# A change to a kernel

A Trainium2 kernel in Tile for eight cores. Each change is traced through the code before it is run; then its result is given, and at the end why.

## The inputs

From the reference program:

~~~python
kernel_name = 'mk_flamingo_gated_d1_seqx_r8_a0ae12'
~~~

The reference program's inputs, by name, type and shape, before any split over the cores:

~~~text
x: bfloat16 [16, 64, 256]
ctx_2048: bfloat16 [16, 64, 256]
g_xattn: bfloat16 [1]
g_ffn: bfloat16 [1]
L0_xattn_Wq: bfloat16 [64, 64]
L0_xattn_bq: bfloat16 [64]
L0_xattn_Wk: bfloat16 [64, 64]
L0_xattn_bk: bfloat16 [64]
L0_xattn_Wv: bfloat16 [64, 64]
L0_xattn_bv: bfloat16 [64]
L0_xattn_Wo: bfloat16 [64, 64]
L0_xattn_bo: bfloat16 [64]
L0_ffn_w_gating: bfloat16 [2, 256, 1024]
L0_ffn_w_linear: bfloat16 [1024, 256]
~~~

## The kernel

This version passes the check below.

~~~python
from contextlib import ExitStack
from itertools import zip_longest
import ml_dtypes
import numpy as np
from concourse import bass, mybir
ALL = ("core_a", "core_b", "hbm")
ACT = mybir.ActivationFunctionType
OP = mybir.AluOpType
BF = mybir.dt.bfloat16
F32 = mybir.dt.float32
U32 = mybir.dt.uint32
U16 = mybir.dt.uint16
def input_shard_spec():
    return {
        "x": (ALL, None, None),
        "ctx_2048": (ALL, None, None),
        "L0_ffn_w_gating": (None, None, ALL),
        "L0_ffn_w_linear": (ALL, None),
    }
def _tables():
    d, t = 4, 256
    theta = 1.0 / 10000.0 ** (np.arange(0, d, 2, dtype=np.float32) / d)
    idx = np.arange(t, dtype=np.float32)[:, None] * theta[None, :]
    idx2 = np.concatenate([idx, idx], -1)
    cos = np.ones((8, t), np.float32)
    sin = np.zeros((8, t), np.float32)
    cos[:4] = np.cos(idx2).T
    sin[:4] = np.sin(idx2).T
    cos, sin = np.tile(cos, (16, 1)), np.tile(sin, (16, 1))
    eye = np.eye(128, dtype=np.float32)
    rot = np.zeros((128, 128), np.float32)
    pair = np.tile(np.eye(128, 64, dtype=np.float32), (1, 2))
    for o in range(128):
        if o % 8 in (0, 1):
            rot[o + 2, o] = -1.0
        elif o % 8 in (2, 3):
            rot[o - 2, o] = 1.0
    block = np.kron(np.eye(2, dtype=np.float32), np.ones((64, 64), np.float32))
    mask = np.zeros((128, 4), np.float32)
    for p in range(128):
        mask[p, (p // 8) % 4] = 1.0
    rot = np.tile(rot[:, 0:64], (1, 2))
    return np.concatenate([pair, rot, block, mask], 1), np.concatenate([cos, sin], 1), eye
def kernel(tc, ins, outs):
    nc = tc.nc
    V, S, G, PE, Y = nc.vector, nc.scalar, nc.gpsimd, nc.tensor, nc.sync
    ta, tb, te = (nc.inline_tensor(t.astype(ml_dtypes.bfloat16), name="tab_%d" % i) for i, t in enumerate(_tables()))
    out = outs[0]
    with tc.tile_pool(name="sb", bufs=1) as sb, tc.tile_pool(name="sp", bufs=4) as spool, \
            tc.tile_pool(name="ps", bufs=1, space=bass.MemoryType.PSUM) as ps:
        def sbt(shape, dt, name):
            return sb.tile(shape, dt, name=name)
        def pst(shape, tag, dt=F32, bufs=None):
            return ps.tile(shape, dt, name="p" + tag, tag=tag, **({"bufs": bufs} if bufs else {}))
        def twice(ap):
            return ap.unsqueeze(1).to_broadcast([ap.shape[0], 2, ap.shape[1]])
        xt = sbt([128, 256], BF, "xt")
        ct = sbt([128, 256], BF, "ct")
        ca = sbt([128, 388], BF, "ca")
        cs = sbt([128, 512], BF, "cs")
        w = {n: sbt([64, 128], BF, "w" + n) for n in "qkvo"}
        ce = sbt([128, 128], BF, "ce")
        bcol = sbt([64, 2], BF, "bcol")
        bov = sbt([64, 1], BF, "bov")
        bv = sbt([128, 64], BF, "bv")
        gt = sbt([128, 2], BF, "gt")
        mine = sbt([128, 768], BF, "mine")
        every = sbt([128, 8, 768], BF, "every")
        def load_w(eng, n):
            return eng.dma_start(out=w[n][:].rearrange("p (a c) -> p a c", a=2), in_=twice(ins["L0_xattn_W" + n][:, :]))
        def load_b(j, n):
            return G.dma_start(out=bcol[:, j:j + 1], in_=ins["L0_xattn_b" + n][:].unsqueeze(1))
        idle = sbt([128, 256], BF, "idle")
        full1 = sbt([128, 1], BF, "full1")
        half = sbt([64, 1], F32, "half")
        eps = sbt([128, 1], F32, "eps")
        wt = {n: sbt([128, 2, 128], BF, "wt" + n) for n in "kqv"}
        vm = sbt([128, 2, 2, 8, 9], BF, "vm")
        wot, at = sbt([128, 64], BF, "wot"), sbt([128, 2, 256], BF, "at")
        xq = sbt([128, 2, 2, 256], BF, "xq")
        with tc.manual_schedule():
            Y.dma_start(out=xt[:], in_=ins["x"][:, :, :].rearrange("b c t -> (b c) t"))
            early = [load_w(G, "k")]
            S.preload_act_table_set("natural_log_exp_and_others")
            Y.dma_start(out=ca[:], in_=ta[:, :])
            early += [load_b(0, "k"), load_b(1, "q")]
            Y.dma_start(out=ct[:], in_=ins["ctx_2048"][:, :, :].rearrange("b c t -> (b c) t"))
            load_w(Y, "q")
            Y.dma_start(out=cs[:], in_=tb[:, :])
            Y.dma_start(out=ce[:], in_=te[:, :])
            load_w(Y, "v")
            early.append(G.dma_start(out=bv[:], in_=ins["L0_xattn_bv"][:].partition_broadcast(128)))
            Y.dma_start(out=mine[:, 0:512].rearrange("p (a h) -> p a h", a=4),
                        in_=ins["L0_ffn_w_gating"][:, :, :].rearrange("g (k p) h -> p (g k) h", p=128))
            Y.dma_start(out=mine[:, 512:768], in_=ins["L0_ffn_w_linear"][:, :])
            load_w(Y, "o")
            early.append(G.dma_start(out=gt[:, 0:1], in_=ins["g_xattn"][:].partition_broadcast(128)))
            early.append(G.dma_start(out=gt[:, 1:2], in_=ins["g_ffn"][:].partition_broadcast(128)))
            early.append(G.dma_start(out=bov[:], in_=ins["L0_xattn_bo"][:].unsqueeze(1)))
            V.memset(idle[:], 0.0)
            V.memset(full1[:], 1.0)
            V.memset(eps[:], 1e-5)
            V.memset(half[:], -0.5)
            for n in "qv":
                V.memset(wt[n][:], 0.0)
            V.memset(wot[64:128], 0.0)
            V.memset(at[64:128], 0.0)
            V.memset(xq[64:128], 0.0)
            V.memset(vm[:, :, :, :, 8:9], 1.0)
        eye, pair, rot, block, mask = ce[:], ca[0:64, 0:128], ca[0:64, 128:256], ca[:, 256:384], ca[:, 384:388]
        cos, sin = cs[:, 0:256], cs[:, 256:512]
        def split(y, m, src, rows, n, nm, wide=False, last=V):
            e = sbt([rows, n], U16, "qe" + nm)
            bits = src.bitcast(U16)
            if wide:
                bits = bits.rearrange("p (n i) -> p n i", i=2)[:, :, 1]
            return [
                lambda: V.tensor_scalar(out=e[:], in0=bits, scalar1=0x7F80, scalar2=0x0040,
                                        op0=OP.bitwise_and, op1=OP.bitwise_or),
                lambda: V.tensor_scalar(out=m, in0=e[:].bitcast(BF), scalar1=-16.0, scalar2=-0.375,
                                        op0=OP.mult, op1=OP.min)
            ] + [lambda c=c: last.tensor_tensor(out=y[:, c], in0=src[:, c], in1=m[:, c], op=OP.subtract)
                 for c in ((slice(0, n // 2), slice(n // 2, n)) if wide else (slice(0, n),))]
        def quant(dst, src, rows, n, nm, last=V):
            m = sbt([rows, n], BF, "qm" + nm)
            y = sbt([rows, n], BF, "qy" + nm)
            return split(y[:], m[:], src, rows, n, nm, last=last) + [
                lambda: last.tensor_tensor(out=dst, in0=y[:], in1=m[:], op=OP.add)]
        def run(*lists):
            for steps in zip_longest(*lists):
                for step in steps:
                    if step:
                        step()
        class Norm:
            def __init__(self, rows, nm):
                self.rows = rows
                self.st, self.mv, self.ln, self.rs = (
                    sbt([rows, n], F32, t + nm) for t, n in (("st", 6), ("mv", 2), ("ln", 1), ("rs", 1)))
            def stats(self, src):
                V.bn_stats(out=self.st[:], in_=src)
                V.bn_aggr(out=self.mv[:], in_=self.st[:])
            def scale_pool(self):
                V.tensor_scalar(out=self.ln[:], in0=self.mv[:, 1:2], scalar1=1e-5, scalar2=None, op0=OP.add)
                G.tensor_tensor(out=self.rs[:], in0=self.ln[:], in1=half[:], op=OP.pow)
            def scale(self):
                S.activation(out=self.ln[:], in_=self.mv[:, 1:2], func=ACT.Ln, bias=eps[0:self.rows])
                S.activation(out=self.rs[:], in_=self.ln[:], func=ACT.Exp, scale=-0.5)
            def apply(self, dst, src):
                V.tensor_scalar(out=dst, in0=src, scalar1=self.mv[:, 0:1], scalar2=self.rs[:],
                                op0=OP.subtract, op1=OP.mult)
        order = ExitStack()
        order.enter_context(tc.manual_schedule(
            engines={mybir.EngineType.PE, mybir.EngineType.DVE, mybir.EngineType.Activation, mybir.EngineType.Pool}))
        xn = sbt([128, 256], BF, "xn")
        n1 = Norm(128, "1")
        def turned(nm, mats, tag):
            p = ps.tile([128, len(mats), 2, 64], F32, name="pt" + nm, tag=tag, **({"bufs": 2} if tag == "s" else {}))
            for i, mat in enumerate(mats):
                PE.matmul(p[:, i], lhsT=w[nm][:], rhs=mat, start=True, stop=True)
            return p
        def blocks(nm, p):
            for a in range(2):
                rows = slice(64 * a, 64 * a + 64)
                S.copy(out=wt[nm][rows, 0:p.shape[1], rows], in_=p[rows, :, a, :])
        def project(nm, src, tags):
            p = [pst([128, 256], tag) for tag in tags]
            for u in range(2):
                PE.matmul(p[u][:], lhsT=wt[nm][:, u, :], rhs=src, start=True, stop=True)
            return p
        n1.stats(xt[:])
        pb = pst([128, 2, 2], "m")
        ptk = turned("k", (rot, pair), "s")
        n1.scale()
        V.tensor_tensor(out=wt["k"][:], in0=ptk[:].rearrange("p i a c -> p i (a c)"),
                        in1=block.unsqueeze(1).to_broadcast([128, 2, 128]), op=OP.mult)
        n1.apply(xn[:], xt[:])
        ptq = turned("q", (rot, pair), "s")
        pk = project("k", ct[:], "ab")
        for i, mat in enumerate((rot, pair)):
            PE.matmul(pb[:, i], lhsT=mat, rhs=bcol[:], start=True, stop=True)
        blocks("q", ptq)
        maskf = sbt([128, 4], F32, "maskf")
        S.copy(out=maskf[:], in_=mask)
        bias = sbt([128, 4], F32, "bias")
        V.tensor_copy(out=bias[:], in_=pb[:].rearrange("p i n -> p (i n)"))
        ra, rb, rp = ({n: sbt([128, 256], BF, t + n) for n in "kq"} for t in ("ra", "rb", "rp"))
        km = [sbt([128, 256], BF, "km%d" % j) for j in range(4)]
        def masked(j):
            V.tensor_scalar(out=km[j][:], in0=rp["k"][:], scalar1=maskf[:, j:j + 1], scalar2=None, op0=OP.mult)
        pq = project("q", xn[:], "om")
        pairs = list(zip("kq", (pk, pq), range(2)))
        for n, p, i in pairs:
            S.activation(out=ra[n][:], in_=p[1][:], func=ACT.Identity, bias=bias[:, 2 + i:3 + i])
            V.scalar_tensor_tensor(out=rb[n][:], in0=p[0][:], scalar=bias[:, i:i + 1], in1=sin, op0=OP.add, op1=OP.mult)
        for n, p, i in pairs:
            V.tensor_tensor(out=ra[n][:], in0=ra[n][:], in1=cos, op=OP.mult)
        for n, p, i in pairs:
            V.tensor_tensor(out=rp[n][:], in0=ra[n][:], in1=rb[n][:], op=OP.add)
        masked(0)
        kr, qr = rp["k"], rp["q"]
        px = {}
        def kept_x(b):
            px[b] = pst([64, 256], "ao"[b])
            PE.matmul(px[b][:], lhsT=eye[:, 64 * b:64 * b + 64], rhs=xt[:], start=True, stop=False)
        ptv = turned("v", (pair,), "m")
        blocks("v", ptv)
        def scores(b, j):
            s = pst([128, 2, 2, 256], "s", bufs=2)
            for kt in range(2):
                for u in range(2):
                    g = 2 * b + u
                    rows = slice(32 * g, 32 * g + 32)
                    PE.matmul(s[:, u, kt, :], lhsT=km[j][rows, 128 * kt:128 * kt + 128], rhs=qr[rows, :],
                              start=True, stop=True, tile_position=(32 * g, 0))
            return s
        def exps(s):
            pt = spool.tile([128, 2, 2, 256], BF, name="pt")
            S.activation(out=pt[:], in_=s[:], func=ACT.Exp, scale=float(1 / np.sqrt(8.0)))
            return pt
        def values(pt, b, j):
            for u in range(2):
                h = 4 * u + j
                for qt in range(2):
                    for kt in range(2):
                        PE.matmul(po[b][:, qt, h, :], lhsT=pt[:, u, kt, 128 * qt:128 * qt + 128],
                                  rhs=vm[:, b, kt, h, :], start=(kt == 0), stop=(kt == 1))
        steps = [(b, j) for b in range(2) for j in range(4)]
        queue = [scores(*steps[0])]
        masked(1)
        queue.append(scores(*steps[1]))
        pv = pst([128, 2, 2, 64], "m")
        for kt in range(2):
            PE.matmul(pv[:, kt], lhsT=ct[:, 128 * kt:128 * kt + 128], rhs=wt["v"][:, 0, :], start=True, stop=True)
        pw = pst([64, 64], "o")
        PE.matmul(pw[:], lhsT=w["o"][:, 0:64], rhs=pair[:, 0:64], start=True, stop=True)
        masked(2)
        masked(3)
        mineq = sbt([128, 768], BF, "mineq")
        wq = quant(mineq[:], mine[:], 128, 768, "w")
        run(wq[:2])
        for kt in range(2):
            V.tensor_tensor(out=vm[:, :, kt, :, 0:8], in0=pv[:, kt].rearrange("p b (h d) -> p b h d", d=8),
                            in1=bv[:].rearrange("p (h d) -> p h d", d=8).unsqueeze(1).to_broadcast([128, 2, 8, 8]),
                            op=OP.add)
        V.tensor_copy(out=wot[0:64], in_=pw[:])
        run(wq[2:])
        po = [pst([128, 2, 8, 9], tag) for tag in "ob"]
        kept_x(0)
        tg = sbt([128, 2], F32, "tg")
        S.activation(out=tg[:], in_=gt[:], func=ACT.Exp, scale=2.0)
        with tc.collective(replica_groups=[list(range(8))], shared_outs=[every[:]], sems=1) as cc:
            for s in cc.barrier_signals:
                for e in early:
                    tc.add_manual_dep(s, e.ins.name, mybir.DependencyInfo(
                        mybir.DependencyClass.NoSync, mybir.DependencyReason.DATA), reason="loads first")
            (recv,) = cc.sems
            inc = cc.remote_dma_broadcast_einops(every[:], mineq[:], remote_sem=recv, repeat="R p f -> S p R f")
            cc.wait_inc(recv, inc, acquire=[every[:]])
        V.tensor_scalar(out=tg[:], in0=tg[:], scalar1=1.0, scalar2=None, op0=OP.add)
        V.reciprocal(out=tg[:], in_=tg[:])
        V.tensor_scalar(out=tg[:], in0=tg[:], scalar1=-2.0, scalar2=1.0, op0=OP.mult, op1=OP.add)
        bot = sbt([64, 1], F32, "bot")
        V.tensor_scalar(out=bot[:], in0=bov[:], scalar1=tg[0:64, 0:1], scalar2=None, op0=OP.mult)
        full = sbt([64, 2, 8, 256], BF, "full")
        x1 = sbt([64, 2, 256], F32, "x1")
        xqt = sbt([128, 2, 2, 64], BF, "xqt")
        on = sbt([128, 2, 2, 8, 8], BF, "on")
        xn2 = sbt([64, 2, 256], F32, "xn2")
        n2 = [Norm(64, "2%d" % b) for b in range(2)]
        act = sbt([128, 2, 8, 64], BF, "act")
        res = sbt([64, 2, 256], BF, "res")
        rz = sbt([128, 2, 2, 8], F32, "rz")
        def divide(b, po=po):
            return [
                lambda: V.reciprocal(out=rz[:, b].unsqueeze(3), in_=po[b][:, :, :, 8:9]),
                lambda: V.scalar_tensor_tensor(
                    out=on[:, b], in0=po[b][:, :, :, 0:8], scalar=tg[:, 0:1],
                    in1=rz[:, b].unsqueeze(3).to_broadcast([128, 2, 8, 8]), op0=OP.mult, op1=OP.mult)]
        def turn(b):
            p = pst([64, 2, 128], "m", BF)
            for qt in range(2):
                PE.transpose(p[:, qt, :], on[:, b, qt].rearrange("p h d -> p (h d)"), eye)
            return lambda copy=V.tensor_copy: copy(out=at[0:64, b], in_=p[:].rearrange("p q t -> p (q t)"))
        def rounded(b):
            return split(xq[0:64, b, 0], xq[0:64, b, 1], xn2[:, b], 64, 256, "x%d" % b, wide=True)
        def residual(b):
            S.activation(out=x1[:, b], in_=px[b][:], func=ACT.Identity, bias=bot[:])
        def turn2(b):
            p = pst([128, 2, 64], "m")
            for kt in range(2):
                for i in range(2):
                    PE.matmul(p[:, kt, :], lhsT=xq[:, b, i, 128 * kt:128 * kt + 128], rhs=eye[:, 0:64],
                              start=(i == 0), stop=(i == 1))
            return p
        def ffn1(b, dst, lo, hi):
            for g in range(2):
                for r in range(lo, hi):
                    for kt in range(2):
                        PE.matmul(dst[g][:, r - lo, :], lhsT=every[:, r, (2 * g + kt) * 128:(2 * g + kt + 1) * 128],
                                  rhs=xqt[:, b, kt], start=(kt == 0), stop=(kt == 1))
        def gelu(b, src, lo, n, nm=""):
            ge, li = (sbt([128, 64 * n], BF, "%s%d%d" % (t + nm, b, lo)) for t in ("ge", "li"))
            gate, lin = (t.rearrange("p r n -> p (r n)") for t in src)
            S.activation(out=ge[:], in_=gate, func=ACT.Gelu_apprx_tanh)
            S.copy(out=li[:], in_=lin)
            return ge[:], li[:]
        def product(b, pair, lo, n, nm="", last=V):
            pr = sbt([128, 64 * n], BF, "pr%s%d%d" % (nm, b, lo))
            args = pr[:], 128, 64 * n, "a%s%d%d" % (nm, b, lo)
            return [lambda: V.tensor_tensor(out=pr[:], in0=pair[0], in1=pair[1], op=OP.mult)] + quant(
                act[:, b, lo:lo + n].rearrange("p r n -> p (r n)"), *args, last=last)
        def ffn2(b, pf):
            n = 256 // len(pf)
            for c in range(2):
                for i, p in enumerate(pf):
                    for r in range(4 * c, 4 * c + 4):
                        PE.matmul(p[:], lhsT=act[:, b, r, :], rhs=every[:, r, 512 + n * i:512 + n * i + n],
                                  start=(r == 0), stop=(r == 7))
        def final(b, pf):
            n = 256 // len(pf)
            for i, p in enumerate(pf):
                cols = slice(n * i, n * i + n)
                V.scalar_tensor_tensor(out=res[:, b, cols], in0=p[:], scalar=tg[0:64, 1:2], in1=x1[:, b, cols],
                                       op0=OP.mult, op1=OP.add)
        def again(pf0):
            po2 = pst([128, 2, 2, 8, 9], "o")
            po = [po2[:, b] for b in range(2)]
            scale = float(1 / np.sqrt(8.0))
            for b in range(2):
                for h in range(8):
                    g, j = 2 * b + h // 4, h % 4
                    rows = slice(32 * g, 32 * g + 32)
                    for qt in range(2):
                        s = pst([128, 256], "s", bufs=2)
                        PE.matmul(s[:], lhsT=qr[rows, 128 * qt:128 * qt + 128], rhs=km[j][rows, :],
                                  start=True, stop=True, tile_position=(32 * g, 0))
                        mx = spool.tile([128, 1], F32, name="mx")
                        V.tensor_reduce(out=mx[:], in_=s[:], axis=mybir.AxisListType.X, op=OP.max)
                        V.tensor_scalar(out=mx[:], in0=mx[:], scalar1=-scale, scalar2=None, op0=OP.mult)
                        pt = spool.tile([128, 256], BF, name="pta")
                        S.activation(out=pt[:], in_=s[:], func=ACT.Exp, scale=scale, bias=mx[:])
                        p = pst([128, 2, 128], "a", BF)
                        for kt in range(2):
                            PE.transpose(p[:, kt, :], pt[:, 128 * kt:128 * kt + 128], eye)
                        pk = spool.tile([128, 2, 128], BF, name="pka")
                        V.tensor_copy(out=pk[:], in_=p[:])
                        for kt in range(2):
                            PE.matmul(po[b][:, qt, h, :], lhsT=pk[:, kt, :], rhs=vm[:, b, kt, h, :],
                                      start=(kt == 0), stop=(kt == 1))
            for b in range(2):
                run(divide(b, po))
                turn(b)()
                px = pst([64, 256], "a")
                PE.matmul(px[:], lhsT=eye[:, 64 * b:64 * b + 64], rhs=xt[:], start=True, stop=False)
                PE.matmul(px[:], lhsT=wot[:], rhs=at[:, b], start=False, stop=True)
                n2[b].stats(px[:])
                n2[b].scale()
                n2[b].apply(xn2[:, b], px[:])
                V.tensor_scalar(out=x1[:, b], in0=px[:], scalar1=bot[:], scalar2=None, op0=OP.add)
                run(split(xq[0:64, b, 0], xq[0:64, b, 1], xn2[:, b], 64, 256, "z%d" % b, wide=True))
                p = turn2(b)
                V.tensor_copy(out=xqt[:, b], in_=p[:])
                for c in range(2):
                    f = pst([128, 2, 4, 64], "s", bufs=2)
                    f = [f[:, g] for g in range(2)]
                    ffn1(b, f, 4 * c, 4 * c + 4)
                    run(product(b, gelu(b, f, 4 * c, 4, "z"), 4 * c, 4, "z"))
            ffn2(0, pf0)
        for i in range(8):
            pt = exps(queue[i])
            if i + 2 < 8:
                queue.append(scores(*steps[i + 2]))
            if i == 5:
                turn(0)()
            values(pt, *steps[i])
            if i == 3:
                run(divide(0))
            if i == 5:
                PE.matmul(px[0][:], lhsT=wot[:], rhs=at[:, 0], start=False, stop=True)
                n2[0].stats(px[0][:])
        kept_x(1)
        dm = pst([128, 2, 2, 256], "s", bufs=2)
        def warm(n, m=0):
            for k in n * [256] + m * [64]:
                PE.matmul(dm[:, 0, 0, 0:k], lhsT=idle[:, 0:128], rhs=idle[:, 0:k], start=True, stop=True)
        run(divide(1), [n2[0].scale_pool])
        kept = sbt([128, 32], F32, "kept")
        good = sbt([128, 32], BF, "good")
        rzf = rz[:].rearrange("p b q h -> p (b q h)")
        G.tensor_scalar(out=kept[:], in0=rzf, scalar1=1e-30, scalar2=1e30, op0=OP.max, op1=OP.min)
        G.tensor_tensor(out=kept[:], in0=kept[:], in1=rzf, op=OP.subtract)
        G.tensor_scalar(out=good[:], in0=kept[:], scalar1=0.0, scalar2=None, op0=OP.is_equal)
        warm(2, 2)
        n2[0].apply(xn2[:, 0], px[0][:])
        turn(1)(S.copy)
        residual(0)
        q0 = rounded(0)
        warm(2, 1)
        PE.matmul(px[1][:], lhsT=wot[:], rhs=at[:, 1], start=False, stop=True)
        warm(3, 2)
        run(q0[:2], [None, lambda: V.bn_stats(out=n2[1].st[:], in_=px[1][:])])
        run(q0[2:3])
        V.bn_aggr(out=n2[1].mv[:], in_=n2[1].st[:])
        run(q0[3:])
        p = turn2(0)
        warm(2)
        n2[1].scale()
        S.copy(out=xqt[:, 0], in_=p[:])
        S.preload_act_table_set("gelu_apprx_tanh_and_others")
        n2[1].apply(xn2[:, 1], px[1][:])
        f0 = [ps.tile([128, 2, 4, 64], F32, name="f0%d" % c, tag="sa"[c], **({"bufs": 2} if c == 0 else {})) for c in range(2)]
        f0 = [[t[:, g] for g in range(2)] for t in f0]
        for c in range(2):
            ffn1(0, f0[c], 4 * c, 4 * c + 4)
        warm(2)
        g0 = [gelu(0, f0[0], 0, 4)]
        run(rounded(1))
        p = turn2(1)
        warm(3)
        S.copy(out=xqt[:, 1], in_=p[:])
        g0.append(gelu(0, f0[1], 4, 4))
        a = [product(0, g0[c], 4 * c, 4, last=(G, V)[c]) for c in range(2)]
        f1 = [[pst([128, 4, 64], t, bufs=2 if t == "s" else None) for t in tags] for tags in ("bm", "sa")]
        g1 = []
        for c in range(2):
            ffn1(1, f1[c], 4 * c, 4 * c + 4)
            g1.append(gelu(1, f1[c], 4 * c, 4))
        residual(1)
        c = [product(1, g1[i], 4 * i, 4) for i in range(2)]
        run(a[0] + a[1][:2])
        run(c[0][:2], a[1][2:4])
        run([c[1][0], c[0][2], c[1][1], a[1][4], c[0][3], c[1][2], c[0][4], c[1][3], c[1][4]])
        pg = pst([1, 32], "s", bufs=2)
        PE.matmul(pg[:], lhsT=full1[:], rhs=good[:], start=True, stop=True)
        each, total = sbt([1, 32], F32, "each"), sbt([1, 1], F32, "total")
        flag = sbt([1, 1], mybir.dt.int32, "flag")
        S.activation(out=each[:], in_=pg[:], func=ACT.Copy, accum_out=total[:])
        S.copy(out=flag[:], in_=total[:])
        pf0 = [pst([64, 256], "b")]
        ffn2(0, pf0)
        count = nc.values_load(flag[:], engines=(mybir.EngineType.PE, mybir.EngineType.DVE, mybir.EngineType.Activation),
                               min_val=0, max_val=4096)
        def finish():
            pf1 = [pst([64, 128], tag) for tag in "mo"]
            ffn2(1, pf1)
            final(0, pf0)
            final(1, pf1)
        with tc.If(count >= 4096, preferred_fallthrough_block=True) as safe:
            finish()
        with safe.Else():
            again(pf0)
            finish()
        order.close()
        with tc.collective(replica_groups=[list(range(8))], shared_outs=[full[:]], sems=3) as cc:
            for sem, b, rows in zip(cc.sems, (0, 1, 1), (slice(0, 64), slice(0, 32), slice(32, 64))):
                inc = cc.remote_dma_broadcast_einops(full[rows, b], res[rows, b], remote_sem=sem, repeat="R p f -> S p R f")
                cc.wait_inc(sem, inc, acquire=[full[rows, b]])
                eng = S if rows.start else Y
                eng.dma_start(out=out[:, rows, :].rearrange("(r b) c t -> b c r t", b=2)[b], in_=full[rows, b])
~~~

## The check

Each version is built for the chip and then run in the instruction-level simulator with its race detector on. The run must end, and the outputs must be finite and agree with the reference within bounds. A version can fail by a data race, a semaphore race, a deadlock, NaN or inf, wrong values, a read of memory that it has not written, or a refusal by the build. The simulator fills memory that was never written with NaN and refuses most reads of bytes that still belong to an earlier tile. Tile gives a tile its slot at its first write; tiles of one tag take their slots in the order in which the code first writes them, while other ready work may be reordered; a deadlock over slots is found when the kernel is built.

## Change 1, to the kernel above

~~~diff
--- before.py
+++ after.py
@@ -237,17 +237,21 @@
         masked(3)
         mineq = sbt([128, 768], BF, "mineq")
         wq = quant(mineq[:], mine[:], 128, 768, "w")
+        tg = sbt([128, 2], F32, "tg")
+        S.activation(out=tg[:], in_=gt[:], func=ACT.Exp, scale=2.0)
         run(wq[:2])
         for kt in range(2):
             V.tensor_tensor(out=vm[:, :, kt, :, 0:8], in0=pv[:, kt].rearrange("p b (h d) -> p b h d", d=8),
                             in1=bv[:].rearrange("p (h d) -> p h d", d=8).unsqueeze(1).to_broadcast([128, 2, 8, 8]),
                             op=OP.add)
         V.tensor_copy(out=wot[0:64], in_=pw[:])
+        V.tensor_scalar(out=tg[:], in0=tg[:], scalar1=1.0, scalar2=None, op0=OP.add)
+        V.reciprocal(out=tg[:], in_=tg[:])
+        V.tensor_scalar(out=tg[:], in0=tg[:], scalar1=-2.0, scalar2=1.0, op0=OP.mult, op1=OP.add)
         run(wq[2:])
+        V.tensor_scalar(out=mineq[:, 512:768], in0=mineq[:, 512:768], scalar1=tg[:, 1:2], scalar2=None, op0=OP.mult)
         po = [pst([128, 2, 8, 9], tag) for tag in "ob"]
         kept_x(0)
-        tg = sbt([128, 2], F32, "tg")
-        S.activation(out=tg[:], in_=gt[:], func=ACT.Exp, scale=2.0)
         with tc.collective(replica_groups=[list(range(8))], shared_outs=[every[:]], sems=1) as cc:
             for s in cc.barrier_signals:
                 for e in early:
@@ -256,13 +260,9 @@
             (recv,) = cc.sems
             inc = cc.remote_dma_broadcast_einops(every[:], mineq[:], remote_sem=recv, repeat="R p f -> S p R f")
             cc.wait_inc(recv, inc, acquire=[every[:]])
-        V.tensor_scalar(out=tg[:], in0=tg[:], scalar1=1.0, scalar2=None, op0=OP.add)
-        V.reciprocal(out=tg[:], in_=tg[:])
-        V.tensor_scalar(out=tg[:], in0=tg[:], scalar1=-2.0, scalar2=1.0, op0=OP.mult, op1=OP.add)
         bot = sbt([64, 1], F32, "bot")
         V.tensor_scalar(out=bot[:], in0=bov[:], scalar1=tg[0:64, 0:1], scalar2=None, op0=OP.mult)
         full = sbt([64, 2, 8, 256], BF, "full")
-        x1 = sbt([64, 2, 256], F32, "x1")
         xqt = sbt([128, 2, 2, 64], BF, "xqt")
         on = sbt([128, 2, 2, 8, 8], BF, "on")
         xn2 = sbt([64, 2, 256], F32, "xn2")
@@ -276,17 +276,15 @@
                 lambda: V.scalar_tensor_tensor(
                     out=on[:, b], in0=po[b][:, :, :, 0:8], scalar=tg[:, 0:1],
                     in1=rz[:, b].unsqueeze(3).to_broadcast([128, 2, 8, 8]), op0=OP.mult, op1=OP.mult)]
-        def turn(b):
-            p = pst([64, 2, 128], "m", BF)
+        def turn(b, tag="m"):
+            p = pst([64, 2, 128], tag, BF)
             for qt in range(2):
                 PE.transpose(p[:, qt, :], on[:, b, qt].rearrange("p h d -> p (h d)"), eye)
             return lambda copy=V.tensor_copy: copy(out=at[0:64, b], in_=p[:].rearrange("p q t -> p (q t)"))
         def rounded(b):
             return split(xq[0:64, b, 0], xq[0:64, b, 1], xn2[:, b], 64, 256, "x%d" % b, wide=True)
-        def residual(b):
-            S.activation(out=x1[:, b], in_=px[b][:], func=ACT.Identity, bias=bot[:])
-        def turn2(b):
-            p = pst([128, 2, 64], "m")
+        def turn2(b, tag="m"):
+            p = pst([128, 2, 64], tag)
             for kt in range(2):
                 for i in range(2):
                     PE.matmul(p[:, kt, :], lhsT=xq[:, b, i, 128 * kt:128 * kt + 128], rhs=eye[:, 0:64],
@@ -309,21 +307,32 @@
             args = pr[:], 128, 64 * n, "a%s%d%d" % (nm, b, lo)
             return [lambda: V.tensor_tensor(out=pr[:], in0=pair[0], in1=pair[1], op=OP.mult)] + quant(
                 act[:, b, lo:lo + n].rearrange("p r n -> p (r n)"), *args, last=last)
+        def opened(b, pf):
+            n = 256 // len(pf)
+            for i, p in enumerate(pf):
+                cols = slice(n * i, n * i + n)
+                PE.matmul(p[:], lhsT=eye[:, 64 * b:64 * b + 64], rhs=xt[:, cols], start=True, stop=False)
+                PE.matmul(p[:], lhsT=wot[:], rhs=at[:, b, cols], start=False, stop=False)
         def ffn2(b, pf):
             n = 256 // len(pf)
             for c in range(2):
                 for i, p in enumerate(pf):
                     for r in range(4 * c, 4 * c + 4):
                         PE.matmul(p[:], lhsT=act[:, b, r, :], rhs=every[:, r, 512 + n * i:512 + n * i + n],
-                                  start=(r == 0), stop=(r == 7))
+                                  start=False, stop=(r == 7))
         def final(b, pf):
             n = 256 // len(pf)
             for i, p in enumerate(pf):
-                cols = slice(n * i, n * i + n)
-                V.scalar_tensor_tensor(out=res[:, b, cols], in0=p[:], scalar=tg[0:64, 1:2], in1=x1[:, b, cols],
-                                       op0=OP.mult, op1=OP.add)
-        def again(pf0):
-            po2 = pst([128, 2, 2, 8, 9], "o")
+                to = res[:, b, n * i:n * i + n]
+                if i == 0:
+                    S.activation(out=to, in_=p[:], func=ACT.Identity, bias=bot[:])
+                else:
+                    V.tensor_scalar(out=to, in0=p[:], scalar1=bot[:], scalar2=None, op0=OP.add)
+        def again(pf0, pf1):
+            sc = pst([128, 2, 2, 256], "s", bufs=2)
+            po2 = pst([128, 2, 2, 8, 9], "s", bufs=2)
+            p = pst([128, 2, 128], "a", BF)
+            s = sc[:, 0, 0, :]
             po = [po2[:, b] for b in range(2)]
             scale = float(1 / np.sqrt(8.0))
             for b in range(2):
@@ -331,15 +340,13 @@
                     g, j = 2 * b + h // 4, h % 4
                     rows = slice(32 * g, 32 * g + 32)
                     for qt in range(2):
-                        s = pst([128, 256], "s", bufs=2)
-                        PE.matmul(s[:], lhsT=qr[rows, 128 * qt:128 * qt + 128], rhs=km[j][rows, :],
+                        PE.matmul(s, lhsT=qr[rows, 128 * qt:128 * qt + 128], rhs=km[j][rows, :],
                                   start=True, stop=True, tile_position=(32 * g, 0))
                         mx = spool.tile([128, 1], F32, name="mx")
-                        V.tensor_reduce(out=mx[:], in_=s[:], axis=mybir.AxisListType.X, op=OP.max)
+                        V.tensor_reduce(out=mx[:], in_=s, axis=mybir.AxisListType.X, op=OP.max)
                         V.tensor_scalar(out=mx[:], in0=mx[:], scalar1=-scale, scalar2=None, op0=OP.mult)
                         pt = spool.tile([128, 256], BF, name="pta")
-                        S.activation(out=pt[:], in_=s[:], func=ACT.Exp, scale=scale, bias=mx[:])
-                        p = pst([128, 2, 128], "a", BF)
+                        S.activation(out=pt[:], in_=s, func=ACT.Exp, scale=scale, bias=mx[:])
                         for kt in range(2):
                             PE.transpose(p[:, kt, :], pt[:, 128 * kt:128 * kt + 128], eye)
                         pk = spool.tile([128, 2, 128], BF, name="pka")
@@ -347,25 +354,27 @@
                         for kt in range(2):
                             PE.matmul(po[b][:, qt, h, :], lhsT=pk[:, kt, :], rhs=vm[:, b, kt, h, :],
                                       start=(kt == 0), stop=(kt == 1))
+            run(divide(0, po) + divide(1, po))
             for b in range(2):
-                run(divide(b, po))
-                turn(b)()
+                turn(b, "a")()
                 px = pst([64, 256], "a")
                 PE.matmul(px[:], lhsT=eye[:, 64 * b:64 * b + 64], rhs=xt[:], start=True, stop=False)
                 PE.matmul(px[:], lhsT=wot[:], rhs=at[:, b], start=False, stop=True)
                 n2[b].stats(px[:])
                 n2[b].scale()
                 n2[b].apply(xn2[:, b], px[:])
-                V.tensor_scalar(out=x1[:, b], in0=px[:], scalar1=bot[:], scalar2=None, op0=OP.add)
                 run(split(xq[0:64, b, 0], xq[0:64, b, 1], xn2[:, b], 64, 256, "z%d" % b, wide=True))
-                p = turn2(b)
+                p = turn2(b, "a")
                 V.tensor_copy(out=xqt[:, b], in_=p[:])
                 for c in range(2):
                     f = pst([128, 2, 4, 64], "s", bufs=2)
                     f = [f[:, g] for g in range(2)]
                     ffn1(b, f, 4 * c, 4 * c + 4)
                     run(product(b, gelu(b, f, 4 * c, 4, "z"), 4 * c, 4, "z"))
+            opened(0, pf0)
+            opened(1, pf1)
             ffn2(0, pf0)
+            final(0, pf0)
         for i in range(8):
             pt = exps(queue[i])
             if i + 2 < 8:
@@ -393,7 +402,6 @@
         warm(2, 2)
         n2[0].apply(xn2[:, 0], px[0][:])
         turn(1)(S.copy)
-        residual(0)
         q0 = rounded(0)
         warm(2, 1)
         PE.matmul(px[1][:], lhsT=wot[:], rhs=at[:, 1], start=False, stop=True)
@@ -425,30 +433,30 @@
         for c in range(2):
             ffn1(1, f1[c], 4 * c, 4 * c + 4)
             g1.append(gelu(1, f1[c], 4 * c, 4))
-        residual(1)
         c = [product(1, g1[i], 4 * i, 4) for i in range(2)]
         run(a[0] + a[1][:2])
         run(c[0][:2], a[1][2:4])
-        run([c[1][0], c[0][2], c[1][1], a[1][4], c[0][3], c[1][2], c[0][4], c[1][3], c[1][4]])
+        run([c[1][0], a[1][4], c[0][2], c[1][1], c[0][3], c[1][2], c[0][4], c[1][3], c[1][4]])
         pg = pst([1, 32], "s", bufs=2)
         PE.matmul(pg[:], lhsT=full1[:], rhs=good[:], start=True, stop=True)
         each, total = sbt([1, 32], F32, "each"), sbt([1, 1], F32, "total")
         flag = sbt([1, 1], mybir.dt.int32, "flag")
         S.activation(out=each[:], in_=pg[:], func=ACT.Copy, accum_out=total[:])
         S.copy(out=flag[:], in_=total[:])
-        pf0 = [pst([64, 256], "b")]
+        pf0, pf1 = [pst([64, 256], "b")], [pst([64, 128], tag) for tag in "mo"]
+        opened(0, pf0)
+        opened(1, pf1)
         ffn2(0, pf0)
+        final(0, pf0)
         count = nc.values_load(flag[:], engines=(mybir.EngineType.PE, mybir.EngineType.DVE, mybir.EngineType.Activation),
                                min_val=0, max_val=4096)
         def finish():
-            pf1 = [pst([64, 128], tag) for tag in "mo"]
             ffn2(1, pf1)
-            final(0, pf0)
             final(1, pf1)
         with tc.If(count >= 4096, preferred_fallthrough_block=True) as safe:
             finish()
         with safe.Else():
-            again(pf0)
+            again(pf0, pf1)
             finish()
         order.close()
         with tc.collective(replica_groups=[list(range(8))], shared_outs=[full[:]], sems=3) as cc:
~~~

### Trace

1. The diff, hunk by hunk:
- Hunk 1: `tg` is made and exponentiated before `run(wq[:2])`. Its three V ops follow `wot`. After `run(wq[2:])`, `mineq[:, 512:768]` is scaled by `tg[:, 1:2]`.
- Hunk 2: the late `tg` ops and `x1` go.
- Hunk 3: `turn` and `turn2` take a tag, and `residual` goes.
- Hunk 4: `opened` is new, `ffn2` uses `start=False`, `final` adds only `bot`, and `again` takes `pf1`, with `sc` and `po2` on "s" and `p` on "a".
- Hunk 5: `again` runs both divides first, uses tag "a", and ends with `opened`, `ffn2(0)`, `final(0)`.
- Hunks 6 and 7: `residual(0)` and `residual(1)` go, and `a[1][4]` moves up.
- Hunk 8: `pf0` ("b") and `pf1` ("m", "o") are made, opened, and `final(0)` runs before `values_load`.

2. Algebra. Before: out = ffn·tg1 + (x + Wo·at + bot). Now `opened` puts `eye[:, 64b:64b+64]`·`xt` and `wot`·`at[:, b]` into the accumulator, and `ffn2` adds act·(W·tg1). `final` adds `bot`. `at` already holds the factor `tg[:, 0:1]` from `divide`, and `bot` is `bov`·tg0. The terms are the same, each once.

3. Is `mineq` scaled on every core before it is sent? `run(wq[2:])` writes all 768 columns on V, then V scales 512 to 767, then `cc.remote_dma_broadcast_einops(every[:], mineq[:]...)` reads them. The tracked dependency runs from the scale to the send. The columns match `mine[:, 512:768]`, the linear weight, and `ffn2` reads `every[:, r, 512 + ...]`. `g_ffn` is not in `input_shard_spec`, so every core has the same gate. The gating columns 0 to 511 stay unscaled.

4. What does the scaling cost in precision? The quantised weight times tg1 is rounded to bf16, about 2^-9 relative per weight and of mixed sign over the sum. The result is written to `res` in BF, which rounds at the same step. `xt` through an identity in bf16 with fp32 accumulation is exact. In effect the error stays at the size of the output rounding.

5. Who writes `tg` before the new reads? S writes it by Exp of `gt`, whose columns come from two G DMAs issued at the start. V then adds 1, takes the reciprocal and maps by -2, +1. This precedes the mineq scale, `bot` and `divide`. S meets the Exp after `blocks("v", ptv)` and before `exps(queue[0])`. It waits only for early DMAs, so no cycle forms. The operands are SBUF, F32 scalar and BF data, legal for V.

6. PSUM budget. "s" is 2·2·256·4 = 4096 bytes, two banks, times 2 = 4 banks. "m", "a", "b", "o" take one each. The total is 8, unchanged. `po2` is 2·2·8·9·4 = 1152 bytes per partition, inside one bank and inside an "s" slot.

7. Slots on the main path. `pf0` on "b" follows `f1[0][0]`, read by the Gelu of `gelu(1, f1[0], ...)`. `pf1[0]` on "m" follows `f1[0][1]`, read by `S.copy`. `pf1[1]` on "o" follows `px[1]`, whose last reader is now `n2[1].apply(xn2[:, 1], px[1][:])`, long before. `f0[1]` on "a" follows `px[0]`, last read by `n2[0].apply`. None of those readers is queued behind the new matmuls on its engine, so every slot can be freed.

8. Accumulation bits. `opened` starts each of three tiles with `start=True` over the whole tile: [64,256] in "b", [64,128] in "m" and in "o". A `first_mm` clears its whole bank over the written quadrants, as the Trainium skill's PSUM page says, so could one group clear another? The three groups are in three different banks, and the only other matmul near, `pg`, is done in "s". Every later matmul adds on set bits. The stop falls at r = 7, before `final` reads.

9. Shapes. For `pf1`, n = 128, cols 0:128 and 128:256. `xt[:, cols]` is [128,128] and `at[:, b, cols]` is [128,128]. M is 64 from `wot` and the eye slice. Rows 64 to 127 of `at` and `wot` were cleared by memset, so K = 128 reads no unwritten bytes. `at[0:64, 1]` was written by `turn(1)(S.copy)`.

10. V order in hunk 7. After `a[1][2:4]` the list is c1[0], a1[4], c0[2], c1[1], c0[3], c1[2], c0[4], c1[3], c1[4]. Each product list has 5 entries (mult, e, m, subtract, add). a1 runs 0,1 | 2,3 | 4. c0 runs 0,1 | 2,3,4. c1 runs 0 to 4. None is missing, and each follows its input.

11. `final`. For i = 0, S Identity with `bias=bot[:]` reads PSUM and writes BF SBUF. For i = 1, V adds `bot`. `final(0, pf0)` covers 256 columns with one tile, and `final(1, pf1)` covers 0:128 by S and 128:256 by V. All of `res` is written. Identity ran after the gelu table switch before too, and the ScalarE page of the Trainium skill has the back end place a load before any activation that needs one.

12. `res[:, 0]` is now written before the If and again in Else. Could the sending DMA leave before the Else write? The If is scheduled as one unit and the output collective is traced after it, so the read depends on both writers. In the fall-through the pre-If S write stands, tracked to the send.

13. Else slots. `sc` takes one "s", `po2` the other, `p` takes "a". Each reuse of `s` (`sc[:, 0, 0, :]`) waits for the max and the Exp, and each reuse of `p` waits for the `pk` copy. Does `f` on "s" find a slot? `run(divide(0, po) + divide(1, po))` precedes it, so both `po2` halves are read by then, and `sc` is finished. That ordering is present. On "a" the chain is p, turn, px, turn2 for each b, each read before the next first write. "m", "o", "b" are held by `pf1` and `pf0`, and no new tile in `again` asks for them; the "m" default is overridden by `turn(b, "a")` and `turn2(b, "a")`.

14. Does the Else reuse stale accumulators? `opened(0, pf0)` and `opened(1, pf1)` start again with `start=True` after `at` was rebuilt, so the old partial sums are overwritten. `pf1` has an unstopped group restarted there. For the values on the chip this does no harm: no read lies between, and the Trainium skill says that setting `last_mm` has no observable effect on hardware. With ordinary inputs the count is 128·32 = 4096, so this branch is not taken.

15. Leftover names. `x1` and `residual` have no remaining use in the printed code. `finish` closes over the `pf1` defined above it. `px` local to `again` shadows the dictionary, as intended.

16. Weighing. No fault was found on the taken path. The riskiest new access is `pf1` opened outside the If and continued inside it, closed by separate banks "b", "m", "o" and by `stop=(r == 7)` before `final`. Next is the sent, scaled `mineq`, closed by its place before the collective. The remaining doubt is a rule of the builder on tiles that cross the If, and the tolerance. The forecast is a pass.

Verdict before the run: it passes the check (chance of passing: 84 in 100).

### Result

The version passed the check.

## Why change 1 passed

A near version deadlocked:

~~~text
concourse.bass_interp.DeadlockException: Deadlock detected!
Tile po_642 (needed by I-655, InstMatmult from kernel.py::356) is waiting for a slot of tag 'o' of pool 'ps' (bufs=1); all of that tag's slots are held by po_597.
If the tiles on a line above must be live at the same time, raise bufs= for their tag or give some of them another tag.
Core 0, ins I-656, InstMatmult from kernel.py::356 deadlocked waiting for instruction I-655, InstMatmult from kernel.py::356 to start in instruction I-656
Core 0, ins I-658, InstMatmult from kernel.py::343 deadlocked waiting for instruction I-656, InstMatmult from kernel.py::356 to start in instruction I-658
[cut]
~~~

From that version to this one:

~~~diff
--- before.py
+++ after.py
@@ -277,6 +277,6 @@
                     out=on[:, b], in0=po[b][:, :, :, 0:8], scalar=tg[:, 0:1],
                     in1=rz[:, b].unsqueeze(3).to_broadcast([128, 2, 8, 8]), op0=OP.mult, op1=OP.mult)]
-        def turn(b):
-            p = pst([64, 2, 128], "m", BF)
+        def turn(b, tag="m"):
+            p = pst([64, 2, 128], tag, BF)
             for qt in range(2):
                 PE.transpose(p[:, qt, :], on[:, b, qt].rearrange("p h d -> p (h d)"), eye)
@@ -284,6 +284,6 @@
         def rounded(b):
             return split(xq[0:64, b, 0], xq[0:64, b, 1], xn2[:, b], 64, 256, "x%d" % b, wide=True)
-        def turn2(b):
-            p = pst([128, 2, 64], "m")
+        def turn2(b, tag="m"):
+            p = pst([128, 2, 64], tag)
             for kt in range(2):
                 for i in range(2):
@@ -308,12 +308,10 @@
             return [lambda: V.tensor_tensor(out=pr[:], in0=pair[0], in1=pair[1], op=OP.mult)] + quant(
                 act[:, b, lo:lo + n].rearrange("p r n -> p (r n)"), *args, last=last)
-        def opened(b, tags):
-            n = 256 // len(tags)
-            pf = [pst([64, n], tag) for tag in tags]
+        def opened(b, pf):
+            n = 256 // len(pf)
             for i, p in enumerate(pf):
                 cols = slice(n * i, n * i + n)
                 PE.matmul(p[:], lhsT=eye[:, 64 * b:64 * b + 64], rhs=xt[:, cols], start=True, stop=False)
                 PE.matmul(p[:], lhsT=wot[:], rhs=at[:, b, cols], start=False, stop=False)
-            return pf
         def ffn2(b, pf):
             n = 256 // len(pf)
@@ -331,6 +329,9 @@
                 else:
                     V.tensor_scalar(out=to, in0=p[:], scalar1=bot[:], scalar2=None, op0=OP.add)
-        def again():
-            po2 = pst([128, 2, 2, 8, 9], "o")
+        def again(pf0, pf1):
+            sc = pst([128, 2, 2, 256], "s", bufs=2)
+            po2 = pst([128, 2, 2, 8, 9], "s", bufs=2)
+            p = pst([128, 2, 128], "a", BF)
+            s = sc[:, 0, 0, :]
             po = [po2[:, b] for b in range(2)]
             scale = float(1 / np.sqrt(8.0))
@@ -340,13 +341,11 @@
                     rows = slice(32 * g, 32 * g + 32)
                     for qt in range(2):
-                        s = pst([128, 256], "s", bufs=2)
-                        PE.matmul(s[:], lhsT=qr[rows, 128 * qt:128 * qt + 128], rhs=km[j][rows, :],
+                        PE.matmul(s, lhsT=qr[rows, 128 * qt:128 * qt + 128], rhs=km[j][rows, :],
                                   start=True, stop=True, tile_position=(32 * g, 0))
                         mx = spool.tile([128, 1], F32, name="mx")
-                        V.tensor_reduce(out=mx[:], in_=s[:], axis=mybir.AxisListType.X, op=OP.max)
+                        V.tensor_reduce(out=mx[:], in_=s, axis=mybir.AxisListType.X, op=OP.max)
                         V.tensor_scalar(out=mx[:], in0=mx[:], scalar1=-scale, scalar2=None, op0=OP.mult)
                         pt = spool.tile([128, 256], BF, name="pta")
-                        S.activation(out=pt[:], in_=s[:], func=ACT.Exp, scale=scale, bias=mx[:])
-                        p = pst([128, 2, 128], "a", BF)
+                        S.activation(out=pt[:], in_=s, func=ACT.Exp, scale=scale, bias=mx[:])
                         for kt in range(2):
                             PE.transpose(p[:, kt, :], pt[:, 128 * kt:128 * kt + 128], eye)
@@ -356,7 +355,7 @@
                             PE.matmul(po[b][:, qt, h, :], lhsT=pk[:, kt, :], rhs=vm[:, b, kt, h, :],
                                       start=(kt == 0), stop=(kt == 1))
+            run(divide(0, po) + divide(1, po))
             for b in range(2):
-                run(divide(b, po))
-                turn(b)()
+                turn(b, "a")()
                 px = pst([64, 256], "a")
                 PE.matmul(px[:], lhsT=eye[:, 64 * b:64 * b + 64], rhs=xt[:], start=True, stop=False)
@@ -366,5 +365,5 @@
                 n2[b].apply(xn2[:, b], px[:])
                 run(split(xq[0:64, b, 0], xq[0:64, b, 1], xn2[:, b], 64, 256, "z%d" % b, wide=True))
-                p = turn2(b)
+                p = turn2(b, "a")
                 V.tensor_copy(out=xqt[:, b], in_=p[:])
                 for c in range(2):
@@ -373,8 +372,8 @@
                     ffn1(b, f, 4 * c, 4 * c + 4)
                     run(product(b, gelu(b, f, 4 * c, 4, "z"), 4 * c, 4, "z"))
-            pf0, pf1 = opened(0, "b"), opened(1, "mo")
+            opened(0, pf0)
+            opened(1, pf1)
             ffn2(0, pf0)
             final(0, pf0)
-            return pf1
         for i in range(8):
             pt = exps(queue[i])
@@ -445,16 +444,19 @@
         S.activation(out=each[:], in_=pg[:], func=ACT.Copy, accum_out=total[:])
         S.copy(out=flag[:], in_=total[:])
-        pf0, pf1 = opened(0, "b"), opened(1, "mo")
+        pf0, pf1 = [pst([64, 256], "b")], [pst([64, 128], tag) for tag in "mo"]
+        opened(0, pf0)
+        opened(1, pf1)
         ffn2(0, pf0)
         final(0, pf0)
         count = nc.values_load(flag[:], engines=(mybir.EngineType.PE, mybir.EngineType.DVE, mybir.EngineType.Activation),
                                min_val=0, max_val=4096)
-        def finish(pf1):
+        def finish():
             ffn2(1, pf1)
             final(1, pf1)
         with tc.If(count >= 4096, preferred_fallthrough_block=True) as safe:
-            finish(pf1)
+            finish()
         with safe.Else():
-            finish(again())
+            again(pf0, pf1)
+            finish()
         order.close()
         with tc.collective(replica_groups=[list(range(8))], shared_outs=[full[:]], sems=3) as cc:
~~~

The riskiest place is the Else arm. It runs while `pf1` is open on the one-slot tags "m" and "o". The outer `pf1` was first written before `tc.If` and is still read by `finish()`.

The near version shows the break. Its `again()` began with `po2 = pst([128, 2, 2, 8, 9], "o")`, and the message has po_642 waiting for tag 'o' (bufs=1), held by po_597. po_597 is likely the "o" tile of the outer `opened(1, "mo")`. I-655 is likely the first matmul into `po2`. The near version also ended `again()` with a second `opened(0, "b"), opened(1, "mo")`, and its `turn(b)` and `turn2(b)` took "m". Those on "m" and "o" would have asked for held slots too (not run); "b" was free there, since `final(0, pf0)` reads the outer `pf0` for the last time before the If.

This version passes `pf0, pf1` into `again` and restarts those same tiles. `sc` and `po2` take the two "s" slots, freed once `pg` and `f1[1][0]` have been read. `p`, `turn(b, "a")`, `px` and `turn2(b, "a")` follow one another on "a". `run(divide(0, po) + divide(1, po))` ends the reads of `po2` before `f` asks for "s".

In the near version the Else arm never reads the outer `pf1`: its last accesses are in the other arm, in `finish(pf1)`. The message still shows an earlier "o" tile holding the slot, so a tile first written before the If and last used in one arm should be taken to hold its slot in the other arm as well; that is inferred from the message. It is not a chip rule, and the near build gives no program for a chip.

The trace in hindsight. Step 13 decided it: it named `pf1` and `pf0` as holders of "m", "o" and "b" and put every new tile of `again` on "s" or "a".

Step 1 is false on hunk numbers: "Hunks 6 and 7: `residual(0)` and `residual(1)` go". The diff has eight hunks. The call `residual(0)` goes in hunk 7, and `residual(1)`, the `a[1][4]` move and the new `pf0`, `pf1` are all in hunk 8. The both-divides line, given as hunk 5, is in hunk 6. Step 10's "V order in hunk 7" is hunk 8.

Step 4's error size and step 14's "With ordinary inputs" are estimates. The pass settles the tolerance doubt and the doubt on tiles that cross the If. It does not show that the Else arm ran.

To carry over. When accumulators are opened before an If and finished inside its arms, list the single-slot PSUM tags they hold, and check that no tile first written in either arm asks for one of them.
